# A change to a kernel

A Trainium2 kernel in Tile. Each change is traced through the code before it is run; then its result is given, and at the end why.

## The inputs

The reference program's inputs, by name, type and shape:

~~~text
x: float32 [4, 1024, 256]
ctx_1024: float32 [4, 77, 256]
L0_xattn_Wq: float32 [256, 1024]
L0_xattn_bq: float32 [1024]
L0_xattn_Wk: float32 [256, 1024]
L0_xattn_bk: float32 [1024]
L0_xattn_Wv: float32 [256, 1024]
L0_xattn_bv: float32 [1024]
L0_xattn_Wo: float32 [1024, 256]
L0_xattn_bo: float32 [256]
L0_xattn_gamma: float32 [256]
L0_xattn_beta: float32 [256]
L0_ffn_Wg: float32 [256, 32]
L0_ffn_W1: float32 [32, 256, 128]
L0_ffn_W2: float32 [32, 128, 256]
L0_ffn_W3: float32 [32, 256, 128]
L0_ffn_Ws1: float32 [256, 256]
L0_ffn_Ws2: float32 [256, 256]
L0_ffn_Ws3: float32 [256, 256]
~~~

## The kernel

This version passes the check below. Parts that the changes do not touch are left out, as marked.

~~~python
from contextlib import ExitStack, contextmanager
import concourse.bass as bass
import concourse.tile as tile
from concourse import mybir
from concourse.bass import ds
from concourse.masks import make_identity, make_upper_triangular
from concourse._compat import with_exitstack
F32 = mybir.dt.float32
I32 = mybir.dt.int32
U32 = mybir.dt.uint32
AF = mybir.ActivationFunctionType
ALU = mybir.AluOpType
AX = mybir.AxisListType
P = 128
NE = 32
NOSYNC = mybir.DependencyInfo(mybir.DependencyClass.NoSync, mybir.DependencyReason.DATA)
SYNC = mybir.DependencyInfo(mybir.DependencyClass.Sync, mybir.DependencyReason.DATA)
TOPK = 4
LINES = 33
PLACES = LINES * P
AUX = 16
@with_exitstack
# ... lines 23 to 45 left out
):
    nc = tc.nc
    T, D = x.shape
    B, SK, _ = cx.shape
    HD = Wq.shape[1]
    NH, DH = 16, 64
    NM = HD // P
    KC = D // P
    TB = 512
    NB = T // TB
    NC = TB // P
    HS = Ws1.shape[1]
    H = W1.shape[2]
    CAP = 4 * T * TOPK // NE
    NJ = T * TOPK // P + NE
    NA, BA = 48, 5
    NM_ = T * TOPK // P
    BE = 3
    NE_ = NA + NE
    assert BE * TB * TOPK // P + NE <= NE_
    NV = 2 * NE
    RG = 8
    assert BA * TB * TOPK - NE * (P - 1) > (NA - 1) * P
    ROW = D + AUX
    IDX, CODE, WGT, OFF = D, D + TOPK, D + 2 * TOPK, D + 3 * TOPK
    NK = NC * TOPK
    KEYS = NH * SK
    KT = (KEYS + P - 1) // P
    GROUPS = ((0, 6), (6, 11), (11, 16))
    const = ctx.enter_context(tc.tile_pool(name="const", bufs=1))
    dram = ctx.enter_context(tc.tile_pool(name="dram", bufs=1, space=bass.MemoryType.DRAM))
    ps = ctx.enter_context(tc.tile_pool(name="ps", bufs=8, space=bass.MemoryType.PSUM))
    xr = dram.tile([NE * PLACES + P, ROW], F32, tag="xr", name="xr")
    ys = dram.tile([T * TOPK + NJ * P, D], F32, tag="ys", name="ys")
    def bank(name):
        return ps.tile([P, 512], F32, tag="bank", name=name)
    ident = const.tile([P, P], F32, name="ident")
    make_identity(nc, ident)
    tri = const.tile([P, P], F32, name="tri")
    make_upper_triangular(nc, tri, diag=False)
    ones = const.tile([P, P], F32, name="ones")
    nc.gpsimd.memset(ones, 1.0)
    neg_half = const.tile([P, NC], F32, name="neg_half")
    nc.gpsimd.memset(neg_half, -0.5)
    iota_e = const.tile([P, NE], F32, name="iota_e")
    nc.gpsimd.iota(iota_e, [[1, NE]], base=0, channel_multiplier=0, allow_small_or_imprecise_dtypes=True)
    iota_j = const.tile([NV, NJ - NA], F32, name="iota_j")
    nc.gpsimd.iota(iota_j, [[1, NJ - NA]], base=0, channel_multiplier=0, allow_small_or_imprecise_dtypes=True)
    iota_c = const.tile([P, T * TOPK // P], F32, name="iota_c")
    nc.gpsimd.iota(
# ... lines 96 to 98 left out
        channel_multiplier=TOPK,
        allow_small_or_imprecise_dtypes=True,
    )
    iota_p = const.tile([P, 1], F32, name="iota_p")
    nc.gpsimd.iota(iota_p, [[0, 1]], base=0, channel_multiplier=1, allow_small_or_imprecise_dtypes=True)
    first_e = const.tile([NV, 1], F32, name="first_e")
    number = const.tile([NV, 1], F32, name="number")
    later = const.tile([NV, 1], F32, name="later")
    for i in range(2):
        half = slice(i * NE, (i + 1) * NE)
        for dst, base, step in ((first_e, -NE * PLACES, PLACES), (number, 0, 1)):
            nc.gpsimd.iota(
                dst[half],
                [[0, 1]],
                base=base,
                channel_multiplier=step,
                allow_small_or_imprecise_dtypes=True,
            )
        nc.gpsimd.memset(later[half], float(i))
    y0 = [const.tile([P, NC, D], F32, name=f"y0_{b}") for b in range(NB)]
    none = y0[NB - 1].rearrange("p c d -> p (c d)")[:, :ROW]
    nc.gpsimd.memset(none, 0.0)
    nc.gpsimd.memset(none[:, IDX : IDX + TOPK], -1.0)
    nc.gpsimd.memset(none[:, OFF : OFF + 1], 1.0)
    behind = const.tile([P, NJ - NA], F32, name="behind")
    nc.gpsimd.iota(
        behind,
        [[P, NJ - NA]],
# ... lines 127 to 130 left out
    xnd = dram.tile([NB, P, KC, TB], F32, tag="xnd", name="xnd")
    scatters, early, sents = [], [], []
    late_stack, att_stack, bw_stack = ExitStack(), ExitStack(), ExitStack()
    shx = ctx.enter_context(tc.tile_pool(name="shx", bufs=1))
    rt = ctx.enter_context(tc.tile_pool(name="rt", bufs=3, side="right"))
    sm = ctx.enter_context(tc.tile_pool(name="sm", bufs=4, side="right"))
    late = late_stack.enter_context(tc.tile_pool(name="late", bufs=1, side="right"))
    bw = bw_stack.enter_context(tc.tile_pool(name="bw", bufs=1, reuse_waits="tile"))
    gamma_b = late.tile([P, D], F32, name="gamma_b")
    beta_b = late.tile([P, D], F32, name="beta_b")
    wg = late.tile([P, KC, NE], F32, name="wg")
    EW = KC * 2 * H + D
    SEQ = KC * KEYS + KT * D
    we = bw.tile([P, NE * EW], F32, name="we")
# ... lines 145 to 148 left out
    def load_experts(e0, e1, part):
        if part < 4:
            k, i = part // 2, part % 2
            src = (W1, W3)[i][e0:e1, k * P : (k + 1) * P, :].rearrange("e p h -> p e h")
            nc.sync.dma_start(experts[:, e0:e1, (2 * k + i) * H : (2 * k + i + 1) * H], src)
        else:
            nc.sync.dma_start(experts[:, e0:e1, KC * 2 * H :], W2[e0:e1].rearrange("e h d -> h e d"))
# ... lines 156 to 163 left out
    def load(blk):
        nc.sync.dma_start(y0[blk], x[blk * TB : (blk + 1) * TB, :].rearrange("(c p) d -> p c d", p=P))
        return y0[blk]
    def halves(b, k):
        f = KC * HD // 2 // k
        return [y0[b + i].rearrange("p c d -> p (c d)").rearrange("p (k f) -> p k f", f=f) for i in range(2)]
    runs = {}
    @contextmanager
    def as_written():
        block = nc.cur_bb.bb
        if block is not runs.get(None):
            runs.clear()
            runs[None] = block
        n0 = len(block.instructions)
        yield
        assert nc.cur_bb.bb is block
        kinds = {i.name: "row" for i in scatters} | {i.name: "result" for i in sents}
        for i in block.instructions[n0:]:
            kind = kinds.get(i.name)
            before, run, of = runs.get(i.engine, ([], [], None))
            if kind is None or kind != of:
                before, run = run, []
            for name in before:
                tc.add_manual_dep(i, name, NOSYNC, reason="as written")
            runs[i.engine] = before, run + [i.name], kind
    def rstd_of(mv, eps, name):
        ve = sm.tile([P, NC], F32, tag="ve", name=f"ve_{name}")
        nc.gpsimd.tensor_scalar_add(ve, mv[:, :, 1], eps)
        rs = sm.tile([P, NC], F32, tag="rs", name=f"rs_{name}")
        nc.gpsimd.tensor_tensor(rs, ve, neg_half, ALU.pow)
        return rs
    def stats(mv, c, src, name):
        st = sm.tile([P, nc.vector.BN_STATS_DIM], F32, tag="st", name=f"st_{name}")
        nc.vector.bn_stats(st, src)
        nc.vector.bn_aggr(mv[:, c, :], st)
    def shift(mv, rs, name):
        sh = sm.tile([P, NC], F32, tag="sh", name=f"sh_{name}")
        nc.vector.scalar_tensor_tensor(sh, mv[:, :, 0], -1.0, rs, ALU.mult, ALU.mult)
        return sh
    def normal(dst, src, rs, sh, c):
        nc.scalar.activation(dst, src, AF.Identity, bias=sh[:, c : c + 1], scale=rs[:, c : c + 1])
    def means(name):
        return sm.tile([P, NC, 2], F32, tag="mv", name=f"mv_{name}", bufs=6)
    xts, qbs, qTs, mvs, probs, sums, pTs, xns, xnTs, lgs, ohs, tops, rows, hTs, pfs = ({} for _ in range(15))
    cums = {0: late.tile([P, NC, NE], F32, tag="cum", name="cum_0", bufs=2)}
    nc.gpsimd.memset(cums[0][:, 0, :], 0.0)
    NT = NB * NC
    sxs, sgs = {}, {}
    ws13 = shx.tile([P, KC, 2, HS], F32, name="ws13")
    ws2 = shx.tile([P, HS // P, D], F32, name="ws2")
    def measure_in(blk):
        mvs[blk, 1] = means(f"1_{blk}")
        for c in range(NC):
            stats(mvs[blk, 1], c, xts[blk][:, c, :], f"1_{blk}_{c}")
    def scale_in(blk):
        mv = mvs.pop((blk, 1))
        mvs[blk, 1] = mv, rstd_of(mv, 1e-5, f"1_{blk}")
    def norm_in(blk):
        xt = xts[blk]
        mv, rs = mvs.pop((blk, 1))
        sh = shift(mv, rs, f"1_{blk}")
        qb = late.tile([P, NC, D], F32, tag="qb", name=f"qb_{blk}", bufs=3)
        for c in range(NC):
            normal(qb[:, c, :], xt[:, c, :], rs, sh, c)
        qbs[blk] = qb
        mvs[blk] = means(f"2_{blk}")
    def keep(blk, c0, c1):
        for c in range(c0, c1):
            nc.vector.tensor_tensor(y0[blk][:, c, :], xts[blk][:, c, :], beta_b, ALU.add)
    def turn_in(blk):
        qb = qbs[blk]
        qT = wkp.tile([P, KC, TB], F32, tag="qT", name=f"qT_{blk}")
        for k in range(KC):
            pt = bank(f"pqT_{blk}_{k}")
            for c in range(NC):
                nc.tensor.transpose(pt[:, c * P : (c + 1) * P], qb[:, c, k * P : (k + 1) * P], ident)
            nc.scalar.copy(qT[:, k, :], pt)
        qTs[blk] = qT
    def bias_in(blk):
        nc.gpsimd.memset(qTs[blk][0:1, 0, :], 1.0)
    def scores(t, g):
        b, blk, o = t * P // (T // B), t // NC, t % NC * P
        h0, h1 = GROUPS[g]
        if g == 0:
            p = wkp.tile([P, NH, SK], F32, tag="p", name=f"p_{t}")
            su = sm.tile([P, NH], F32, tag="su", name=f"su_{t}", bufs=2)
            mx = sm.tile([P, NH], F32, tag="mx", name=f"mx_{t}", bufs=2)
# ... lines 251 to 264 left out
    def soften(t, g, sv):
        h0, h1 = GROUPS[g]
        su, mx = sums[t]
        for h in range(h0, h1):
            nc.scalar.activation(
                probs[t][:, h, :],
                sv[:, h - h0, :],
                AF.Exp,
                bias=mx[:, h : h + 1],
                accum_out=su[:, h : h + 1],
            )
    def invert(t):
        su, _ = sums[t]
        nc.vector.reciprocal(su, su)
    def divide(t):
        p, (su, _) = probs[t], sums.pop(t)
        for h0, h1 in GROUPS:
            nc.gpsimd.tensor_tensor(
                p[:, h0:h1, :],
                p[:, h0:h1, :],
                su[:, h0:h1].unsqueeze(2).to_broadcast([P, h1 - h0, SK]),
                ALU.mult,
            )
    def turn_p(t, i):
        p = probs[t].rearrange("p h s -> p (h s)")
        if i == 0:
            pTs[t] = wkp.tile([P, KT, P], F32, tag="pT", name=f"pT_{t}")
# ... lines 292 to 308 left out
    def output(t):
        b = t * P // (T // B)
        pT = pTs.pop(t)
        po = bank(f"po_{t}")
        for i in range(KT):
            n = min(P, KEYS - i * P)
            nc.tensor.matmul(
                po[:, :D], pT[:n, i, :], vo[b][:n, i, :], start=(i == 0), stop=(i == KT - 1)
            )
        return po
    def residual(t, po):
        blk, c = t // NC, t % NC
        qb = qbs[blk]
        nc.vector.tensor_tensor(qb[:, c, :], po[:, :D], qb[:, c, :], ALU.add)
        stats(mvs[blk], c, qb[:, c, :], f"2_{t}")
    def measure_out(blk, c0, c1):
        mv = mvs[blk]
        ve = sm.tile([P, NC], F32, tag="ve", name=f"ve_2_{blk}_{c0}")
        nc.gpsimd.tensor_scalar_add(ve[:, c0:c1], mv[:, c0:c1, 1], 1e-3)
        if c0 == 0:
            mvs[blk, 2] = sm.tile([P, NC], F32, tag="rs2", name=f"rs_2_{blk}", bufs=2)
        nc.gpsimd.tensor_tensor(mvs[blk, 2][:, c0:c1], ve[:, c0:c1], neg_half[:, c0:c1], ALU.pow)
# ... lines 331 to 344 left out
    def measure_ffn(blk):
        mv = mvs.pop((blk, 3))
        mvs[blk, 3] = mv, rstd_of(mv, 1e-5, f"3_{blk}")
    def norm_ffn(blk):
        y = y0[blk]
        mv3, rs3 = mvs.pop((blk, 3))
        sh = shift(mv3, rs3, f"3_{blk}")
        xn = rt.tile([P, NC, ROW], F32, tag="xn", name=f"xn_{blk}")
        for c in range(NC):
            normal(xn[:, c, :D], y[:, c, :], rs3, sh, c)
        xns[blk] = xn
    def turn_ffn(blk):
        xn = xns[blk]
        xnT = lt2.tile([P, KC, TB], F32, tag="xnT", name=f"xnT_{blk}", bufs=2)
# ... lines 359 to 382 left out
    def turn_gate(blk):
        pr = sm.tile([P, NC, NE], F32, tag="pr", name=f"pr_{blk}", bufs=2)
        flat = pr.rearrange("p c e -> p (c e)")
        nc.scalar.copy(flat, lgs.pop(blk)[:, :P])
        lt = bank(f"lt_{blk}")
        nc.tensor.transpose(lt[:, :P], flat, ident)
        lgs[blk] = lt, pr
    def chances(blk):
        lt, pr = lgs.pop(blk)
        lv = lt[:, : NC * NE].rearrange("p (c e) -> p c e", e=NE)
        mx = sm.tile([P, NC], F32, tag="rmx", name=f"rmx_{blk}", bufs=2)
        nc.vector.tensor_reduce(mx, lv, AX.X, ALU.max)
        nc.vector.tensor_tensor(pr, lv, mx.unsqueeze(2).to_broadcast([P, NC, NE]), ALU.subtract)
        lgs[blk] = pr
    def powers(blk):
        nc.scalar.activation(lgs[blk], lgs[blk], AF.Exp)
    def choose(blk):
        pr = lgs.pop(blk)
        su = sm.tile([P, NC], F32, tag="rsu", name=f"rsu_{blk}", bufs=2)
        top = sm.tile([P, NC, 8], F32, tag="top", name=f"top_{blk}", bufs=2)
        ti = sm.tile([P, NC, 8], U32, tag="ti", name=f"ti_{blk}", bufs=2)
        for c in range(NC):
            nc.vector.max(top[:, c, :], pr[:, c, :])
            nc.vector.max_index(ti[:, c, :], top[:, c, :], pr[:, c, :])
        nc.vector.tensor_reduce(su, pr, AX.X, ALU.add)
        nc.vector.reciprocal(su, su)
        wt = sm.tile([P, NC, TOPK], F32, tag="wt", name=f"wt_{blk}", bufs=2)
        nc.vector.tensor_tensor(
            wt, top[:, :, :TOPK], su.unsqueeze(2).to_broadcast([P, NC, TOPK]), ALU.mult
        )
        idx = sm.tile([P, NK], F32, tag="idx", name=f"idx_{blk}", bufs=2)
        nc.vector.tensor_copy(idx.rearrange("p (c k) -> p c k", k=TOPK), ti[:, :, :TOPK])
        tops[blk] = wt, idx
    def mark(blk):
        _, idx = tops[blk]
        oh = lt2.tile([P, NK, NE], F32, tag="oh", name=f"oh_{blk}")
        nc.vector.tensor_tensor(
            oh,
            iota_e.unsqueeze(1).to_broadcast([P, NK, NE]),
            idx.unsqueeze(2).to_broadcast([P, NK, NE]),
            ALU.is_equal,
        )
        mask = sm.tile([P, NC, NE], F32, tag="mask", name=f"mask_{blk}", bufs=2)
        nc.vector.tensor_reduce(mask, oh.rearrange("p (c k) e -> p c e k", k=TOPK), AX.X, ALU.add)
        cums[blk + 1] = late.tile([P, NC, NE], F32, tag="cum", name=f"cum_{blk + 1}", bufs=2)
        for c in range(NC):
            to = cums[blk][:, c + 1, :] if c < NC - 1 else cums[blk + 1][:, 0, :]
            nc.vector.tensor_tensor(to, cums[blk][:, c, :], mask[:, c, :], ALU.add)
        ohs[blk] = oh, mask
    def count(blk):
        _, mask = ohs[blk]
        pf = bank(f"pf_{blk}")
        for w, m in ((tri, mask), (ones, cums.pop(blk))):
            nc.tensor.matmul(
                pf[:, : NC * NE], w, m.rearrange("p c e -> p (c e)"), start=(w is tri), stop=(w is ones)
            )
        pfs[blk] = pf
    def place(blk):
        oh, _ = ohs.pop(blk)
        (wt, idx), xn = tops.pop(blk), xns[blk]
        pos = sm.tile([P, NK], F32, tag="pos", name=f"pos_{blk}", bufs=2)
        pf = pfs.pop(blk)
        fours = [a.rearrange("p (c k) -> p c k", k=TOPK) for a in (idx, iota_c[:, blk * NK : (blk + 1) * NK], pos)]
        nc.gpsimd.tensor_copy(xn[:, :, IDX : IDX + TOPK], fours[0])
        nc.gpsimd.tensor_copy(xn[:, :, CODE : CODE + TOPK], fours[1])
        nc.gpsimd.memset(xn[:, :, OFF:], 0.0)
        oh4 = oh.rearrange("p (c k) e -> p c k e", k=TOPK)
        nc.vector.tensor_tensor(
            oh4,
            oh4,
            pf[:, : NC * NE].rearrange("p (c e) -> p c e", e=NE).unsqueeze(2).to_broadcast([P, NC, TOPK, NE]),
            ALU.mult,
        )
        nc.vector.tensor_reduce(pos, oh, AX.X, ALU.add)
        row = sm.tile([P, NK], I32, tag="row", name=f"row_{blk}", bufs=2)
        nc.vector.scalar_tensor_tensor(row, idx, float(PLACES), pos, ALU.mult, ALU.add)
        nc.vector.scalar_tensor_tensor(
            xn[:, :, WGT : WGT + TOPK], fours[2], float(CAP), wt, ALU.is_lt, ALU.mult
        )
        rows[blk] = row
    def send(blk, i0, i1):
        row, xn = rows[blk], xns[blk]
        for i in range(i0, i1):
# ... lines 466 to 480 left out
    def fetch_shared(blk, engine):
        sxs[blk] = sxp.tile([P, KC, TB], F32, tag="sx", name=f"sx_{blk}")
        engine.dma_start(sxs[blk], xnd[blk])
    def shared_in(blk, f, act):
        if f == 0:
            hTs[blk] = hs.tile([P, HS // P, TB], F32, tag="hT", name=f"hT_{blk}")
        xnT = sxs[blk]
        ph = [bank(f"ph{i}_{blk}_{f}") for i in range(2)]
        for i in range(2):
            for k in range(KC):
                nc.tensor.matmul(
                    ph[i],
                    ws13[:, k, i, f * P : (f + 1) * P],
                    xnT[:, k, :],
                    start=(k == 0),
                    stop=(k == KC - 1),
                )
        sg = hs.tile([P, TB], F32, tag="sg", name=f"sg_{blk}_{f}", bufs=2)
        nc.scalar.activation(sg, ph[0], act, scale=0.5 if act == AF.Tanh else 1.0)
        sgs[blk, f] = sg, ph, act
    def shared_mid(blk, f):
        sg, ph, act = sgs.pop((blk, f))
        if act == AF.Silu:
            nc.vector.tensor_tensor(hTs[blk][:, f, :], ph[1], sg, ALU.mult)
        else:
            nc.vector.scalar_tensor_tensor(sg, sg, 1.0, ph[0], ALU.add, ALU.mult)
            nc.vector.scalar_tensor_tensor(hTs[blk][:, f, :], sg, 0.5, ph[1], ALU.mult, ALU.mult)
    def shared_out(blk):
        hT = hTs[blk]
        for c2 in range(NC // 2):
            pz = bank(f"pz_{blk}_{c2}")
            for c in range(2):
                for f in range(HS // P):
                    nc.tensor.matmul(
                        pz[:, c * D : (c + 1) * D],
                        hT[:, f, (2 * c2 + c) * P : (2 * c2 + c + 1) * P],
                        ws2[:, f, :],
                        start=(f == 0),
                        stop=(f == HS // P - 1),
                    )
            sgs[blk, 2 + c2] = pz
    def shared_add(blk, then=None):
        for c2 in range(NC // 2):
            pz = sgs.pop((blk, 2 + c2))
            yv = y0[blk][:, 2 * c2 : 2 * c2 + 2, :].rearrange("p c d -> p (c d)")
            nc.vector.tensor_tensor(yv, pz, yv, ALU.add)
            if then:
                then(2 * blk + c2)
    pairs = {}
    def pairs_of(which, blk, pool=sm):
        pairs[which] = pool.tile([P, 2, NE], F32, tag=f"pairs_{which}", name=f"pairs_{which}", bufs=1)
        nc.vector.tensor_copy(pairs[which], cums[blk][:, 0, :].unsqueeze(1).to_broadcast([P, 2, NE]))
    with tc.tile_pool(name="prep", bufs=1) as prep:
        c_sb = prep.tile([P, NM, D], F32, tag="cw", name="c_sb")[:SK, :B, :]
        nc.sync.dma_start(c_sb, cx.rearrange("b s d -> s b d"))
        brows = prep.tile([NM + KC, P], F32, name="brows")
# ... lines 537 to 539 left out
        QF = HD // 4
# ... lines 541 to 548 left out
        bk_s = prep.tile([P, NM], F32, name="bk_s")
        nc.scalar.dma_start(bk_s, bk)
        bq_s = prep.tile([P, NM], F32, name="bq_s")
# ... lines 552 to 556 left out
        wq = prep.tile([P, KC, HD], F32, name="wq")
# ... lines 558 to 561 left out
        def headed(w, bias, name):
            dst = prep.tile([P, NM, B * SK], F32, tag="kv", name=name)
# ... lines 564 to 596 left out
        with as_written():
            cT = prep.tile([P, KC, B * SK], F32, name="cT")
# ... lines 599 to 605 left out
            bvo_s = prep.tile([P, NM + KC], F32, name="bvo_s")
# ... lines 607 to 636 left out
            wqT = prep.tile([P, NM, D], F32, tag="cw", name="wqT")
# ... lines 638 to 659 left out
    wkp = att_stack.enter_context(tc.tile_pool(name="wkp", bufs=2))
    lt2 = late_stack.enter_context(tc.tile_pool(name="late2", bufs=1, side="right"))
# ... lines 662 to 664 left out
    with as_written():
        for t in range(NT):
# ... lines 667 to 712 left out
            if c == 2 and ahead:
                turn_in(blk + 1)
            if c == 0 and ahead:
                measure_in(blk + 1)
            if c == 1 and old >= 0:
                choose(old)
            if c == 2 and old >= 0:
                mark(old)
            if c == 2 and old + 1 in (BE, BA):
                pairs_of("e" if old + 1 == BE else "a", old + 1)
            if c == 3 and old >= 0:
                place(old)
            invert(t)
            divide(t)
            if c == 1 and ahead:
                norm_in(blk + 1)
            if c == 3 and ffn >= 0:
                norm_ffn(ffn)
            if c == 3:
# ... lines 732 to 741 left out
        sxs[0] = late.tile([P, NC, D], F32, tag="qb", name="sx_0", bufs=3)
# ... lines 743 to 746 left out
        def sends(n):
            for blk, i in left[:n]:
                send(blk, i, i + 1)
            del left[:n]
# ... lines 751 to 769 left out
    hs = hs_stack.enter_context(tc.tile_pool(name="hs", bufs=1))
    tb = hs_stack.enter_context(tc.tile_pool(name="tb", bufs=1))
    tabs = {}
    e_col = tb.tile([NV, P], F32, name="e_col")
    k_a = tb.tile([NV, 1], F32, name="k_a")
    c_e = tb.tile([NV, 1], F32, name="c_e")
    tri_in = tb.tile([NV, NV], F32, name="tri_in")
    same = tb.tile([NV, 2, NE], F32, tag="t1", name="same")
    def tables(which, n):
        def small(name, dt=F32):
            return tb.tile([NV, 1], dt, tag=name, name=f"{name}_{which}")
        def wide(name, p=NV, dt=F32):
            return tb.tile([p, n], dt, tag=f"{name}_{which}" if p != NV else name, name=f"{name}_{which}")
        first = which == "a"
        def counted(src, up, dst):
            p_cnt = bank(f"p_cnt_{src}")
            nc.tensor.matmul(
                p_cnt[:NV, 0:1], pairs[src].rearrange("p i e -> p (i e)"), ones[:, 0:1], start=True, stop=True
            )
            n_up = small("n_up", I32)
            nc.vector.tensor_scalar_add(n_up, p_cnt[:NV, 0:1], float(up))
            n_sh = small("n_sh", I32)
            nc.vector.tensor_single_scalar(n_sh, n_up, 7, op=ALU.logical_shift_right)
            nc.vector.tensor_copy(dst, n_sh)
            return p_cnt
        nt, off, all_ = small("nt"), small("off"), small("all")
        if first:
            counted("e", P - 1, c_e)
            counted("a", 0, all_)
            nc.vector.tensor_scalar(e_col, ones[:NV, :], number, None, ALU.mult)
            nc.vector.tensor_tensor(tri_in, tri[:NV, :NV], ident[:NV, :NV], ALU.add)
            for i in range(2):
                nc.vector.tensor_tensor(same[:, i, :], ident[:NV, :NE], ident[:NV, NE:NV], ALU.add)
            m = small("m")
            nc.vector.tensor_tensor(m, all_, c_e, ALU.min)
            nc.vector.scalar_tensor_tensor(nt, m, -2.0, all_, ALU.mult, ALU.add)
            nc.vector.scalar_tensor_tensor(nt, nt, later, m, ALU.mult, ALU.add)
            nc.vector.tensor_tensor(off, m, later, ALU.mult)
        else:
            p_cnt = counted("z", P - 1, all_)
            most, mid, m = small("most"), small("mid"), small("m")
            nc.vector.tensor_scalar(most, p_cnt[:NV, 0:1], -float(P), 0.0, ALU.add, ALU.max)
            nc.vector.tensor_tensor(mid, c_e, k_a, ALU.max)
            nc.vector.tensor_tensor(m, mid, k_a, ALU.subtract)
            nc.vector.tensor_tensor(nt, all_, mid, ALU.subtract)
            nc.vector.tensor_tensor(nt, nt, m, ALU.subtract)
            nc.vector.scalar_tensor_tensor(nt, nt, later, m, ALU.mult, ALU.add)
            nc.vector.scalar_tensor_tensor(off, m, later, k_a, ALU.mult, ALU.add)
        yield
        p_end = bank(f"p_end_{which}")
        nc.tensor.matmul(p_end[:NV, 0:1], tri_in, nt, start=True, stop=True)
        end, start, base = small("end"), small("start"), small("base")
        nc.vector.tensor_copy(end, p_end[:NV, 0:1])
        nc.vector.tensor_tensor(start, end, nt, ALU.subtract)
        if first:
            nc.vector.tensor_scalar(start, start, float(NA), None, ALU.min)
# ... lines 826 to 833 left out
        oj, t1, t2 = wide("oj"), wide("t1"), wide("t2")
# ... lines 835 to 860 left out
        if not first:
            p_n = bank("p_n")
            nc.tensor.matmul(p_n[0:1, 0:1], nt, ones[:NV, 0:1], start=True, stop=True)
            n_i = tb.tile([1, 1], I32, name="n_i")
            nc.vector.tensor_scalar(n_i, p_n[0:1, 0:1], float(RG - 1 + NA - NM_), 0.0, ALU.add, ALU.max)
            n_more = tb.tile([1, 1], I32, name="n_more")
# ... lines 867 to 919 left out
    sxp = ctx.enter_context(tc.tile_pool(name="sxp", bufs=3, side="right"))
    def registers(table, j0, engine, most):
        _, vals = nc.values_load_multi_w_load_instructions(
            table[0:1, j0 : j0 + RG],
            engines=[engine],
            min_val=0,
            max_val=most,
            skip_runtime_bounds_check_because="whole numbers by their making",
        )
        return vals
    bp_stack = ExitStack()
    bp = bp_stack.enter_context(tc.tile_pool(name="bp", bufs=2, reuse_waits="tile"))
    ev, groups = [], {}
    def table(j):
        return (*tabs["a"], j) if j < NA else (*tabs["z"], j - NA)
    def fetch(j):
        g = bp.tile([P, RG, ROW], F32, tag="g", name=f"g_{j}")
        r_tab, e_tab, _, _, jt = table(j)
        for i, r in enumerate(registers(r_tab, jt, mybir.EngineType.SP, NE * PLACES)):
            got = nc.sync.dma_start(g[:, i, :], xr[ds(r, P), :])
            for x in early if j < NA else scatters:
                tc.add_manual_dep(got.ins, x.name, SYNC, reason="reads what was scattered")
            if j < NA:
                tc.declare_no_dep(got.ins, group="lates", reason="distinct rows")
                tc.add_to_no_dep_group("firsts", got.ins)
        ev.extend(registers(e_tab, jt, mybir.EngineType.PE, NE - 1))
        groups[j // RG] = [g]
    def find(j, step):
# ... lines 948 to 950 left out
        if step == 0:
            eq = bp.tile([P, RG, TOPK], F32, tag="eq", name=f"eq_{j}")
# ... lines 953 to 959 left out
            if again is not None:
                none_ = bp.tile([P, RG], F32, tag="none_", name=f"none_{j}")
                nc.vector.tensor_tensor(none_, g[:, :, OFF], again[:, jt : jt + RG], ALU.max)
                n[2] = none_
        elif step == 1:
            cw = bp.tile([P, RG, 2, TOPK], F32, tag="cw", name=f"cw_{j}")
# ... lines 966 to 971 left out
            own = bp.tile([P, RG, 2], F32, tag="own", name=f"own_{j}")
            nc.vector.tensor_reduce(own, cw, AX.X, ALU.add)
            n.append(own)
        else:
            place_ = bp.tile([P, RG], I32, tag="place", name=f"place_{j}")
            if n[2] is None:
                nc.vector.tensor_copy(place_, n[3][:, :, 0])
            else:
                far = bp.tile([P, RG], F32, tag="far", name=f"far_{j}")
# ... lines 981 to 984 left out
    def expert_in(j, _):
        g = groups[j // RG][0]
        pt = bank(f"pgT_{j}")
        for k in range(KC):
            nc.tensor.transpose(pt[:, k * P : (k + 1) * P], g[:, j % RG, k * P : (k + 1) * P], ident)
        gT = bp.tile([P, KC, P], F32, tag="gT", name=f"gT_{j}")
        nc.vector.tensor_copy(gT.rearrange("p k t -> p (k t)"), pt[:, :D])
        return gT
    def expert_mid(j, gT):
# ... lines 994 to 1002 left out
        h = bp.tile([P, H], F32, tag="h", name=f"h_{j}")
# ... lines 1004 to 1006 left out
    def expert_turn(j, h):
        pt = bank(f"phT_{j}")
        nc.tensor.transpose(pt[:, :P], h, ident)
        hT = bp.tile([P, P], F32, tag="ehT", name=f"ehT_{j}")
        nc.scalar.copy(hT, pt[:, :P])
        return hT
    def expert_out(j, hT):
        if j == NE_:
            assert len(sents) == j
            early_results.extend(sents)
        py = bank(f"py_{j}")
        nc.tensor.matmul(py[:, :D], hT, we[:, ds(ev[j] * EW + KC * 2 * H, D)], start=True, stop=True)
        y = bp.tile([P, D], F32, tag="y", name=f"y_{j}", bufs=6)
        own, place_ = groups[j // RG][3:]
        i = j % RG
        if j < NE_:
            nc.vector.tensor_scalar(y, py[:, :D], own[:, i, 1:2], None, ALU.mult)
        else:
            nc.scalar.activation(y, py[:, :D], AF.Identity, scale=own[:, i, 1:2])
        sent = nc.gpsimd.indirect_dma_start(
            out=ys,
            out_offset=bass.IndirectOffsetOnAxis(ap=place_[:, i : i + 1], axis=0),
            in_=y,
            in_offset=None,
        )
        tc.declare_no_dep(sent.ins, group="results", reason="distinct places")
        tc.add_to_no_dep_group("results", sent.ins)
        if j >= NE_:
            tc.declare_no_dep(sent.ins, group="takes", reason="distinct places")
            tc.add_to_no_dep_group("later results", sent.ins)
        sents.append(sent.ins)
    ysp = ys[: T * TOPK, :].rearrange("(b p k) d -> b p k d", p=P, k=TOPK)
    early_results, taken, adds = [], {}, []
    def take(i):
        g = rt.tile([P, NC, ROW], F32, tag="xn", name=f"gx_{i}")
        g = g.rearrange("p c r -> p (c r)")[:, : TOPK * D].rearrange("p (k d) -> p k d", k=TOPK)
        got = nc.sync.dma_start(g, ysp[i])
        for x in early_results:
            tc.add_manual_dep(got.ins, x.name, SYNC, reason="reads what was scattered")
        tc.declare_no_dep(got.ins, group="later results", reason="distinct places")
        tc.add_to_no_dep_group("takes", got.ins)
        taken[i] = g
    def add_taken(i, step):
        g, yv = taken[i], y0[i // NC][:, i % NC, :]
        if step == 0:
            nc.vector.tensor_tensor(g[:, :2, :], g[:, :2, :], g[:, 2:, :], ALU.add)
        else:
            nc.vector.tensor_tensor(yv, yv, g[:, step - 1, :], ALU.add)
        if step == TOPK // 2 and i + 3 < BE * NC:
            take(i + 3)
    HC = NC // 2
    def store(hb, engine=nc.scalar):
        blk, c0 = hb // 2, hb % 2 * HC
        r0 = hb * HC * P
        engine.dma_start(
            out[r0 : r0 + HC * P, :].rearrange("(c p) d -> p c d", p=P), y0[blk][:, c0 : c0 + HC, :]
        )
    steps = [expert_in, expert_mid, expert_turn, expert_out]
    made = {}
    adds = [(i, step) for i in range(BE * NC) for step in range(1 + TOPK // 2)]
    with as_written():
        fetch(0)
        fetch_shared(1, nc.sync)
        for j in range(NM_ + len(steps)):
            if j % RG == 1 and j + RG - 1 <= NM_:
                fetch(j + RG - 1)
            if j in (4 * RG + 4, 5 * RG + 4, 6 * RG + 4):
# ... lines 1074 to 1083 left out
            for blk, j0 in ((1, 3), (2, NM_)):
# ... lines 1085 to 1089 left out
                if j == j0 + 2:
                    shared_mid(blk, 1)
            if j == 6:
                shared_out(1)
            if j == 7:
                shared_add(1)
            if NE_ + 8 <= j < NM_:
                for i, step in adds[:1]:
                    add_taken(i, step)
                    if step == TOPK // 2 and i % HC == 0 and HC <= i <= 2 * NC:
                        store(i // HC - 1, nc.sync)
                del adds[:1]
            if j < NM_ and j % RG in (0, 1, 2):
                find(j // RG * RG, j % RG)
            if j == NM_ - 2 * RG:
                more = {
                    e: nc.values_load(
# ... lines 1107 to 1113 left out
                }
                tc.switch_hint(more, (NJ - NM_) // RG + 1, label="more")
            if j == NM_ + 2:
                fetch_shared(5, nc.scalar)
    assert not adds
    ahead = groups[NM_ // RG][0]
    for n in tc.Switch(more, (NJ - NM_) // RG + 1, hint="more"):
        end = NM_ + n * RG
        groups.clear(), made.clear()
        groups[NM_ // RG] = [ahead]
        del ev[NM_ + RG :]
        with as_written():
            for j in range(NM_, end + len(steps)):
                if j % RG == 1 and j + RG - 1 < end:
                    fetch(j + RG - 1)
                for i, step in enumerate(steps):
                    jj = j - i
                    if NM_ <= jj < end:
                        made[jj, i + 1] = step(jj, made.pop((jj, i), None))
                if j < end and j % RG in (0, 1, 2):
                    find(j // RG * RG, j % RG)
                if j == end:
                    shared_out(2)
                if j == end + 1:
                    shared_add(2)
    bp_stack.close()
    hs_stack.close()
    bw_stack.close()
    hs = ctx.enter_context(tc.tile_pool(name="hs2", bufs=2))
    tl = ctx.enter_context(tc.tile_pool(name="tl", bufs=10))
    ysk = ys[: T * TOPK, :].rearrange("(b c p k) d -> b p c k d", c=HC, p=P, k=TOPK)
    def gather(hb):
        blk, c0 = hb // 2, hb % 2 * HC
        g = tl.tile([P, HC, TOPK, D], F32, tag="gy", name=f"gy_{hb}")
        got = nc.sync.dma_start(g, ysk[hb])
        for x in sents:
            tc.add_manual_dep(got.ins, x.name, SYNC, reason="reads what was scattered")
        return hb, g
    def gathered(hb, g):
        blk, c0 = hb // 2, hb % 2 * HC
        y = y0[blk][:, c0 : c0 + HC, :]
        nc.vector.tensor_tensor(g[:, :, :2, :], g[:, :, :2, :], g[:, :, 2:, :], ALU.add)
        nc.vector.tensor_tensor(y, y, g[:, :, 0, :], ALU.add)
        nc.vector.tensor_tensor(y, y, g[:, :, 1, :], ALU.add)
    with as_written():
        come = {hb: gather(hb) for hb in (12, 13, 6, 7, 14, 15, 8, 9, 10, 11)}
        shared_in(3, 0, AF.Silu)
        shared_in(3, 1, AF.Silu)
        shared_mid(3, 0)
        store(4)
        shared_mid(3, 1)
        shared_in(4, 0, AF.Silu)
        store(5)
        shared_out(3)
        gathered(*come[12])
        shared_mid(4, 0)
        shared_in(4, 1, AF.Silu)
        shared_add(3)
        gathered(*come[13])
        shared_mid(4, 1)
        store(12)
        store(13)
        shared_in(5, 0, AF.Silu)
        shared_out(4)
        gathered(*come[6])
        shared_mid(5, 0)
        shared_in(5, 1, AF.Silu)
        gathered(*come[7])
        shared_add(4)
        shared_mid(5, 1)
        store(6)
        store(7)
        shared_out(5)
        for hb in (14, 15, 8, 9):
            gathered(*come[hb])
            store(hb)
        gathered(*come[10])
        gathered(*come[11])
        shared_add(5, store)
_OUT = ((4, 1024, 256), "float32")
def kernel(**inputs):
    import numpy as _np
    import concourse.bacc as _bacc
    import concourse.tile as _tile
    from concourse import mybir as _mybir
    from concourse.bass_utils import run_bass_kernel_spmd as _run
    given = {k: _np.asarray(a) for k, a in inputs.items()}
    att, ffn = "L0_xattn_", "L0_ffn_"
    def columns(a):
        return a.reshape(-1, P).T
    laid = {
        "x": given["x"].reshape(-1, given["x"].shape[-1]),
        "ctx": given["ctx_1024"],
        "Wq": given[att + "Wq"],
        "bq": columns(given[att + "bq"]),
        "Wk": given[att + "Wk"],
        "bk": columns(given[att + "bk"]),
        "Wv": given[att + "Wv"],
        "bv": given[att + "bv"].reshape(1, -1),
        "Wo": given[att + "Wo"],
        "bo": given[att + "bo"],
        "gamma": given[att + "gamma"],
        "beta": given[att + "beta"],
        "Wg": given[ffn + "Wg"],
        "W1": given[ffn + "W1"],
        "W2": given[ffn + "W2"],
        "W3": given[ffn + "W3"],
        "Ws1": given[ffn + "Ws1"],
        "Ws2": given[ffn + "Ws2"],
        "Ws3": given[ffn + "Ws3"],
    }
    nc = _bacc.Bacc("TRN2", target_bir_lowering=False, num_devices=1)
    arrays, args = {}, []
    for name, a in laid.items():
        a = _np.ascontiguousarray(a)
        arrays[f"in_{name}"] = a
        args.append(nc.dram_tensor(f"in_{name}", a.shape, _mybir.dt.from_np(a.dtype), kind="ExternalInput").ap())
    shape, dtype = _OUT
    o = nc.dram_tensor(
        "out_0", (shape[0] * shape[1], shape[2]), _mybir.dt.from_np(_np.dtype(dtype)), kind="ExternalOutput"
    )
    args.append(o.ap())
    with _tile.TileContext(nc) as tc:
        kernel_body(tc, *args)
    r = _run(nc, [arrays], core_ids=[0])
    return r.results[0]["out_0"].reshape(shape)
~~~

## The check

Each version is built for the chip and then run in the instruction-level simulator with its race detector on. The run must end, and the outputs must be finite and agree with the reference within bounds. A version can fail by a data race, a semaphore race, a deadlock, NaN or inf, wrong values, a read of memory that it has not written, or a refusal by the build. The simulator fills memory that was never written with NaN and refuses most reads of bytes that still belong to an earlier tile. Tile gives a tile its slot at its first write; tiles of one tag take their slots in the order in which the code first writes them, while other ready work may be reordered; a deadlock over slots is found when the kernel is built.

## Change 1, to the kernel above

~~~diff
--- before.py
+++ after.py
@@ -60,10 +60,11 @@
     NJ = T * TOPK // P + NE
     NA, BA = 48, 5
     NM_ = T * TOPK // P
-    BE = 3
+    BE, BM = 3, NB - 2
     NE_ = NA + NE
-    assert BE * TB * TOPK // P + NE <= NE_
-    NV = 2 * NE
+    assert BE * TB * TOPK // P + NE <= NE_ and BM * TB * TOPK // P + NE <= NM_
+    NR = 3
+    NV = NR * NE
     RG = 8
     assert BA * TB * TOPK - NE * (P - 1) > (NA - 1) * P
     ROW = D + AUX
@@ -103,18 +104,16 @@
     nc.gpsimd.iota(iota_p, [[0, 1]], base=0, channel_multiplier=1, allow_small_or_imprecise_dtypes=True)
     first_e = const.tile([NV, 1], F32, name="first_e")
     number = const.tile([NV, 1], F32, name="number")
-    later = const.tile([NV, 1], F32, name="later")
-    for i in range(2):
-        half = slice(i * NE, (i + 1) * NE)
+    for i in range(NR):
+        run = slice(i * NE, (i + 1) * NE)
         for dst, base, step in ((first_e, -NE * PLACES, PLACES), (number, 0, 1)):
             nc.gpsimd.iota(
-                dst[half],
+                dst[run],
                 [[0, 1]],
                 base=base,
                 channel_multiplier=step,
                 allow_small_or_imprecise_dtypes=True,
             )
-        nc.gpsimd.memset(later[half], float(i))
     y0 = [const.tile([P, NC, D], F32, name=f"y0_{b}") for b in range(NB)]
     none = y0[NB - 1].rearrange("p c d -> p (c d)")[:, :ROW]
     nc.gpsimd.memset(none, 0.0)
@@ -422,7 +421,7 @@
             idx.unsqueeze(2).to_broadcast([P, NK, NE]),
             ALU.is_equal,
         )
-        mask = sm.tile([P, NC, NE], F32, tag="mask", name=f"mask_{blk}", bufs=2)
+        mask = sm.tile([P, NC, NE], F32, tag="mask", name=f"mask_{blk}", bufs=1)
         nc.vector.tensor_reduce(mask, oh.rearrange("p (c k) e -> p c e k", k=TOPK), AX.X, ALU.add)
         cums[blk + 1] = late.tile([P, NC, NE], F32, tag="cum", name=f"cum_{blk + 1}", bufs=2)
         for c in range(NC):
@@ -526,10 +525,12 @@
             nc.vector.tensor_tensor(yv, pz, yv, ALU.add)
             if then:
                 then(2 * blk + c2)
+    bounds = sm.tile([P, NR + 1, NE], F32, tag="bounds", name="bounds", bufs=1)
+    nc.gpsimd.memset(bounds, 0.0)
     pairs = {}
     def pairs_of(which, blk, pool=sm):
-        pairs[which] = pool.tile([P, 2, NE], F32, tag=f"pairs_{which}", name=f"pairs_{which}", bufs=1)
-        nc.vector.tensor_copy(pairs[which], cums[blk][:, 0, :].unsqueeze(1).to_broadcast([P, 2, NE]))
+        pairs[which] = pool.tile([P, NR, NE], F32, tag=f"pairs_{which}", name=f"pairs_{which}", bufs=1)
+        nc.vector.tensor_copy(pairs[which], cums[blk][:, 0, :].unsqueeze(1).to_broadcast([P, NR, NE]))
     with tc.tile_pool(name="prep", bufs=1) as prep:
         c_sb = prep.tile([P, NM, D], F32, tag="cw", name="c_sb")[:SK, :B, :]
         nc.sync.dma_start(c_sb, cx.rearrange("b s d -> s b d"))
@@ -718,8 +719,10 @@
                 choose(old)
             if c == 2 and old >= 0:
                 mark(old)
-            if c == 2 and old + 1 in (BE, BA):
-                pairs_of("e" if old + 1 == BE else "a", old + 1)
+            if c == 2 and old + 1 in (BE, BM):
+                nc.vector.tensor_copy(bounds[:, (BE, BM).index(old + 1) + 1, :], cums[old + 1][:, 0, :])
+            if c == 2 and old + 1 == BA:
+                pairs_of("a", BA)
             if c == 3 and old >= 0:
                 place(old)
             invert(t)
@@ -772,19 +775,19 @@
     tabs = {}
     e_col = tb.tile([NV, P], F32, name="e_col")
     k_a = tb.tile([NV, 1], F32, name="k_a")
-    c_e = tb.tile([NV, 1], F32, name="c_e")
+    lo, hi = (tb.tile([NV, 1], F32, name=n) for n in ("lo", "hi"))
     tri_in = tb.tile([NV, NV], F32, name="tri_in")
-    same = tb.tile([NV, 2, NE], F32, tag="t1", name="same")
+    same = tb.tile([NV, NR, NE], F32, tag="t1", name="same")
     def tables(which, n):
         def small(name, dt=F32):
             return tb.tile([NV, 1], dt, tag=name, name=f"{name}_{which}")
         def wide(name, p=NV, dt=F32):
             return tb.tile([p, n], dt, tag=f"{name}_{which}" if p != NV else name, name=f"{name}_{which}")
         first = which == "a"
-        def counted(src, up, dst):
-            p_cnt = bank(f"p_cnt_{src}")
+        def counted(name, of, up, dst):
+            p_cnt = bank(f"p_cnt_{name}")
             nc.tensor.matmul(
-                p_cnt[:NV, 0:1], pairs[src].rearrange("p i e -> p (i e)"), ones[:, 0:1], start=True, stop=True
+                p_cnt[:NV, 0:1], of.rearrange("p i e -> p (i e)"), ones[:, 0:1], start=True, stop=True
             )
             n_up = small("n_up", I32)
             nc.vector.tensor_scalar_add(n_up, p_cnt[:NV, 0:1], float(up))
@@ -793,28 +796,28 @@
             nc.vector.tensor_copy(dst, n_sh)
             return p_cnt
         nt, off, all_ = small("nt"), small("off"), small("all")
+        till = small("till")
         if first:
-            counted("e", P - 1, c_e)
-            counted("a", 0, all_)
+            counted("lo", bounds[:, :NR, :], P - 1, lo)
+            counted("hi", bounds[:, 1:, :], P - 1, hi)
+            nc.vector.memset(hi[(NR - 1) * NE :], float(T))
+            counted("a", pairs["a"], 0, all_)
             nc.vector.tensor_scalar(e_col, ones[:NV, :], number, None, ALU.mult)
             nc.vector.tensor_tensor(tri_in, tri[:NV, :NV], ident[:NV, :NV], ALU.add)
-            for i in range(2):
-                nc.vector.tensor_tensor(same[:, i, :], ident[:NV, :NE], ident[:NV, NE:NV], ALU.add)
-            m = small("m")
-            nc.vector.tensor_tensor(m, all_, c_e, ALU.min)
-            nc.vector.scalar_tensor_tensor(nt, m, -2.0, all_, ALU.mult, ALU.add)
-            nc.vector.scalar_tensor_tensor(nt, nt, later, m, ALU.mult, ALU.add)
-            nc.vector.tensor_tensor(off, m, later, ALU.mult)
+            nc.vector.tensor_tensor(same[:, 0, :], ident[:NV, :NE], ident[:NV, NE : 2 * NE], ALU.add)
+            nc.vector.tensor_tensor(same[:, 0, :], same[:, 0, :], ident[:NV, 2 * NE : NV], ALU.add)
+            for i in range(1, NR):
+                nc.vector.tensor_copy(same[:, i, :], same[:, 0, :])
+            nc.vector.tensor_tensor(off, lo, all_, ALU.min)
+            nc.vector.tensor_tensor(till, hi, all_, ALU.min)
         else:
-            p_cnt = counted("z", P - 1, all_)
-            most, mid, m = small("most"), small("mid"), small("m")
+            p_cnt = counted("z", pairs["z"], P - 1, all_)
+            most = small("most")
             nc.vector.tensor_scalar(most, p_cnt[:NV, 0:1], -float(P), 0.0, ALU.add, ALU.max)
-            nc.vector.tensor_tensor(mid, c_e, k_a, ALU.max)
-            nc.vector.tensor_tensor(m, mid, k_a, ALU.subtract)
-            nc.vector.tensor_tensor(nt, all_, mid, ALU.subtract)
-            nc.vector.tensor_tensor(nt, nt, m, ALU.subtract)
-            nc.vector.scalar_tensor_tensor(nt, nt, later, m, ALU.mult, ALU.add)
-            nc.vector.scalar_tensor_tensor(off, m, later, k_a, ALU.mult, ALU.add)
+            nc.vector.tensor_tensor(off, lo, k_a, ALU.max)
+            nc.vector.tensor_tensor(till, hi, all_, ALU.min)
+            nc.vector.tensor_tensor(till, till, k_a, ALU.max)
+        nc.vector.tensor_tensor(nt, till, off, ALU.subtract)
         yield
         p_end = bank(f"p_end_{which}")
         nc.tensor.matmul(p_end[:NV, 0:1], tri_in, nt, start=True, stop=True)
@@ -1011,9 +1014,9 @@
         nc.scalar.copy(hT, pt[:, :P])
         return hT
     def expert_out(j, hT):
-        if j == NE_:
+        if j in (NE_, NM_) and j not in upto:
             assert len(sents) == j
-            early_results.extend(sents)
+            upto[j] = list(sents)
         py = bank(f"py_{j}")
         nc.tensor.matmul(py[:, :D], hT, we[:, ds(ev[j] * EW + KC * 2 * H, D)], start=True, stop=True)
         y = bp.tile([P, D], F32, tag="y", name=f"y_{j}", bufs=6)
@@ -1031,28 +1034,33 @@
         )
         tc.declare_no_dep(sent.ins, group="results", reason="distinct places")
         tc.add_to_no_dep_group("results", sent.ins)
-        if j >= NE_:
-            tc.declare_no_dep(sent.ins, group="takes", reason="distinct places")
-            tc.add_to_no_dep_group("later results", sent.ins)
+        for j0 in (NE_, NM_):
+            if j >= j0:
+                tc.declare_no_dep(sent.ins, group=f"takes {j0}", reason="distinct places")
+                tc.add_to_no_dep_group(f"results {j0}", sent.ins)
         sents.append(sent.ins)
     ysp = ys[: T * TOPK, :].rearrange("(b p k) d -> b p k d", p=P, k=TOPK)
-    early_results, taken, adds = [], {}, []
+    upto, taken = {}, {}
     def take(i):
         g = rt.tile([P, NC, ROW], F32, tag="xn", name=f"gx_{i}")
         g = g.rearrange("p c r -> p (c r)")[:, : TOPK * D].rearrange("p (k d) -> p k d", k=TOPK)
         got = nc.sync.dma_start(g, ysp[i])
-        for x in early_results:
+        j0 = NE_ if i < BE * NC else NM_
+        if j0 not in upto:
+            assert len(sents) == j0
+            upto[j0] = list(sents)
+        for x in upto[j0]:
             tc.add_manual_dep(got.ins, x.name, SYNC, reason="reads what was scattered")
-        tc.declare_no_dep(got.ins, group="later results", reason="distinct places")
-        tc.add_to_no_dep_group("takes", got.ins)
+        tc.declare_no_dep(got.ins, group=f"results {j0}", reason="distinct places")
+        tc.add_to_no_dep_group(f"takes {j0}", got.ins)
         taken[i] = g
-    def add_taken(i, step):
+    def add_taken(i, step, end):
         g, yv = taken[i], y0[i // NC][:, i % NC, :]
         if step == 0:
             nc.vector.tensor_tensor(g[:, :2, :], g[:, :2, :], g[:, 2:, :], ALU.add)
         else:
             nc.vector.tensor_tensor(yv, yv, g[:, step - 1, :], ALU.add)
-        if step == TOPK // 2 and i + 3 < BE * NC:
+        if step == TOPK // 2 and i + 3 < end:
             take(i + 3)
     HC = NC // 2
     def store(hb, engine=nc.scalar):
@@ -1063,7 +1071,10 @@
         )
     steps = [expert_in, expert_mid, expert_turn, expert_out]
     made = {}
-    adds = [(i, step) for i in range(BE * NC) for step in range(1 + TOPK // 2)]
+    BL = BM - 1
+    adds, adds_l = (
+        [(i, step) for i in range(i0 * NC, i1 * NC) for step in range(1 + TOPK // 2)] for i0, i1 in ((0, BE), (BE, BL))
+    )
     with as_written():
         fetch(0)
         fetch_shared(1, nc.sync)
@@ -1095,7 +1106,7 @@
                 shared_add(1)
             if NE_ + 8 <= j < NM_:
                 for i, step in adds[:1]:
-                    add_taken(i, step)
+                    add_taken(i, step, BE * NC)
                     if step == TOPK // 2 and i % HC == 0 and HC <= i <= 2 * NC:
                         store(i // HC - 1, nc.sync)
                 del adds[:1]
@@ -1115,11 +1126,15 @@
                 tc.switch_hint(more, (NJ - NM_) // RG + 1, label="more")
             if j == NM_ + 2:
                 fetch_shared(5, nc.scalar)
+            if j == NM_ + 3:
+                for i in range(3):
+                    take(BE * NC + i)
     assert not adds
     ahead = groups[NM_ // RG][0]
     for n in tc.Switch(more, (NJ - NM_) // RG + 1, hint="more"):
         end = NM_ + n * RG
         groups.clear(), made.clear()
+        adds = list(adds_l)
         groups[NM_ // RG] = [ahead]
         del ev[NM_ + RG :]
         with as_written():
@@ -1136,11 +1151,17 @@
                     shared_out(2)
                 if j == end + 1:
                     shared_add(2)
+                if j >= NM_ + 3:
+                    for i, step in adds[: 1 + j % 2]:
+                        add_taken(i, step, BL * NC)
+                    del adds[: 1 + j % 2]
+            for i, step in adds:
+                add_taken(i, step, BL * NC)
     bp_stack.close()
     hs_stack.close()
     bw_stack.close()
     hs = ctx.enter_context(tc.tile_pool(name="hs2", bufs=2))
-    tl = ctx.enter_context(tc.tile_pool(name="tl", bufs=10))
+    tl = ctx.enter_context(tc.tile_pool(name="tl", bufs=6))
     ysk = ys[: T * TOPK, :].rearrange("(b c p k) d -> b p c k d", c=HC, p=P, k=TOPK)
     def gather(hb):
         blk, c0 = hb // 2, hb % 2 * HC
@@ -1156,7 +1177,7 @@
         nc.vector.tensor_tensor(y, y, g[:, :, 0, :], ALU.add)
         nc.vector.tensor_tensor(y, y, g[:, :, 1, :], ALU.add)
     with as_written():
-        come = {hb: gather(hb) for hb in (12, 13, 6, 7, 14, 15, 8, 9, 10, 11)}
+        come = {hb: gather(hb) for hb in (12, 13, 14, 15, 10, 11)}
         shared_in(3, 0, AF.Silu)
         shared_in(3, 1, AF.Silu)
         shared_mid(3, 0)
@@ -1165,31 +1186,31 @@
         shared_in(4, 0, AF.Silu)
         store(5)
         shared_out(3)
-        gathered(*come[12])
         shared_mid(4, 0)
         shared_in(4, 1, AF.Silu)
         shared_add(3)
-        gathered(*come[13])
+        gathered(*come[12])
         shared_mid(4, 1)
+        store(6)
+        store(7)
         store(12)
-        store(13)
         shared_in(5, 0, AF.Silu)
         shared_out(4)
-        gathered(*come[6])
+        gathered(*come[13])
         shared_mid(5, 0)
         shared_in(5, 1, AF.Silu)
-        gathered(*come[7])
+        gathered(*come[14])
+        shared_mid(5, 1)
         shared_add(4)
-        shared_mid(5, 1)
-        store(6)
-        store(7)
+        store(13)
+        store(8)
+        store(9)
+        store(14)
         shared_out(5)
-        for hb in (14, 15, 8, 9):
+        for hb in (10, 11, 15):
             gathered(*come[hb])
-            store(hb)
-        gathered(*come[10])
-        gathered(*come[11])
         shared_add(5, store)
+        store(15)
 _OUT = ((4, 1024, 256), "float32")
 def kernel(**inputs):
     import numpy as _np
~~~

### Trace

1. Hunks, in order.
 - Constants: BM = 6, NR = 3, NV = 96 and a second assert.
 - `first_e` and `number` cover 96 partitions; `later` goes.
 - `mask` drops to one slot.
 - `bounds` [128, 4, 32] is new in `sm`, cleared on GpSimd; `pairs` widen to three copies.
 - The main loop copies `cums` into `bounds` at old+1 = 3 and 6; `pairs_e` goes.
 - `tables`: `lo`, `hi`, `till`; `same` has three parts; `nt = till - off`.
 - `expert_out`/`take`: snapshots `upto[80]` and `upto[128]`, and no-dep groups per j0.
 - `adds_l` for i = 12 to 19; three takes at j = 131; the rest inside the Switch.
 - Tail: `tl` 10 to 6 slots, six gathers, stores reordered.

2. Asserts. T = 4096, NB = 8, NM_ = 128, NE_ = 80. 3·512·4/128 + 32 = 80 ≤ 80, and 6·16 + 32 = 128 ≤ 128. Both hold.

3. Constants on 96 partitions. `run` starts at 0, 32 and 64, each writing 32 partitions of both tiles with the same bases, so all 96 are written. The printed readers of `later` are all removed; lines 826 to 833 and 835 to 860 are left out and are not guessed at.

4. Does one `mask` slot deadlock? `mark(b)` writes it and `count(b)` reads it. The call of `count` is left out. `oh` has tag "oh" in `lt2`, a pool with `bufs=1`, and `mark` writes `oh` before `mask`. `place(b)` reads `oh` and pops `pfs`, which `count(b)` sets. As `oh` already has one slot, `place(b)`, and so `count(b)`, comes before `mark(b+1)`. The single mask slot is free whenever `oh` is.

5. `bounds`. Row 0 stays at the memset's zero; rows 1 and 2 get `cums[3]` and `cums[6]`, each just written by `mark(old)` at the same c == 2 and not yet popped by `count`. Row 3 stays zero. Is old = 5 reached in the loop? The definition of `old` is left out. The lag would have to be at most two blocks; the printed `old + 1 == BA` copy needs old = 4 only, so it does not settle this. An unreached row 2 would give wrong tables; nothing printed shows that. This stays a residual doubt.

6. Space in `sm`, per partition: mask -512, bounds +512, pairs_e -256, pairs_a +128. The sum falls by 128 bytes. In `tb`, `tri_in` grows 128 bytes; `lo`, `hi` and `till` replace `c_e`, `mid` and `m`; `same` takes 384 bytes in tag "t1", shared with a wide tile of up to 112·4 = 448. The growth is small and the total cannot be formed.

7. Operands in `counted`. `bounds[:, :3, :]` and `bounds[:, 1:, :]` are contiguous runs of 96 floats, so the rearrange is legal; lhsT is [128, 96] and the output is 96 partitions of one bank. `hi[64:]` starts at a quadrant, and the memset follows the `tensor_copy` into `hi`. The uninitialised-looking third part of `hi` counts the zero row 3 and is then overwritten by 4096. The inputs of each VectorE op here start at partition 0, so the Trainium skill's rule on two SBUF inputs in different quadrants is not touched.

8. Arithmetic of "a". With n3, n6 the counts: lo = (0, ⌈n3/128⌉, ⌈n6/128⌉), hi = (⌈n3/128⌉, ⌈n6/128⌉, 4096), all = ⌊n5/128⌋. Clamping makes the three runs partition [0, all]. Run 3 is empty, because ⌊n5/128⌋ ≤ ⌈n6/128⌉. `same[q, i, e]` is one where q mod 32 = e, the sum of three identity blocks copied three times, so a product with it sums an expert over its runs. Every expert's taken tiles form a prefix, since run 1 of all experts precedes run 2.

9. Arithmetic of "z". Run 1 spans k_a to max(min(hi, all), k_a); run 2 starts at max(lo, k_a). If k_a passes lo of run 2, run 1 has zero tiles. `nt` cannot be negative, as lo ≤ min(hi, all) for final counts. Together the runs cover [k_a, all].

10. Do blocks 0 to 2 finish before tile 80? If "a" holds run 2 tiles, each expert has at most one run 1 tile left (⌈n3/128⌉ - ⌊n5/128⌋ ≤ 1): 48 + 32 = 80. Otherwise run 1 is at most 79 tiles. Do blocks 0 to 5 finish before 128? Σ⌈n6/128⌉ ≤ 96 + 31.75, so at most 127 tiles, and "a" has no run 3 tile. The claim "distinct places" for tiles from 128 against rows of blocks 3 and 4 holds.

11. `take` at j = 131. The loop runs j = 0 to 131. expert_out(127) falls at j = 130, so `len(sents) == 128` at j = 131, given that the left-out step loop stops at NM_. `upto[128]` is set there. Inside the Switch, expert_out(128) finds 128 in `upto` and skips the assert. Takes with i ≥ 12 have SYNC edges to all 128 scatters, and the no-dep group "results 128" contains only j ≥ 128. Scatters 80 to 127 keep their ordinary dependencies with these takes. The Trainium skill says DMAs are ordered by completion semaphore only; the SYNC edges supply it.

12. Slots of `xn`, three. The 36 early adds run one per j from 88 and end at j = 123, so gx_9 to gx_11 are released before gx_12 to gx_14 are written. In a case, j = 131 does two steps, 132 one, and so on; add (12, 2) comes before take(15). The limit is 20: the last take is 19, from i = 16. Case 0 has only j = 131, and the trailing loop empties the list. `adds = list(adds_l)` restores it per case.

13. gx_12 is written outside and its slot reused inside each case, while later cases also read it. Does this wedge the build? `ahead` is the nearest shape: case 3 fetches g_136 and g_144 with two "g" slots, so g_144 takes the slot of `ahead`, which case 4 reads too. That mechanism works there, though `bp` carries `reuse_waits="tile"` and `rt` does not. The printed lines do not show what that option changes, so this is a doubt but not a finding.

14. Queue cycles in the Switch. On SP, take(15) waits for VectorE's adds of gx_12; those need only gx_12's DMA, issued before the Switch. A later fetch sits behind it, and the find that needs this fetch comes after those adds in VectorE order. No cycle forms.

15. Tail. Six gathers fill six slots, each first written once. hb 6 to 9 got their routed sums in the Switch. store(6) and store(7) follow shared_add(3), and store(8) and store(9) follow shared_add(4). Stores 12, 13 and 14 each follow their `gathered`; 10 and 11 are gathered before `shared_add(5, store)`; 15 is last. Each is stored once. PSUM: pz_4 two banks, ph_5_0 two, ph_5_1 two, so six of eight. `hT_5` reuses the slot of `hT_3`, read by shared_out(3) earlier.

16. Weighing. No certain fault was met. The riskiest new access is the read of `ysp[i]` for i = 12 to 19 beside scatters from tile 128 on; `for x in upto[j0]` with the assert BM·16 + 32 ≤ NM_ closes it. What remains is the slot reuse across cases and the unseen `old`. The forecast is a pass.

Verdict before the run: it passes the check (chance of passing: 75 in 100).

### Result

The version deadlocked.

~~~text
DeadlockException: Deadlock detected!
Tile gx_15_8588 (needed by I-8589, InstDMACopy from kernel.py::1047) is waiting for a slot of tag 'xn' of pool 'rt' (bufs=3); all of that tag's slots are held by gx_12_8566, gx_13_8568, gx_14_8570.
If the tiles on a line above must be live at the same time, raise bufs= for their tag or give some of them another tag.
  line 1257, in kernel: with _tile.TileContext(nc) as tc:
~~~

## Trying a fix

The message says that `gx_15` wants one of the three `xn` slots of `rt` while `gx_12`, `gx_13` and `gx_14` hold them. Step 13 raised this reuse as a doubt and let it go. The new block at `j == NM_ + 3` takes 12 to 14 once, before `tc.Switch`. Each of the five cases restores `adds` from `adds_l` and reads these tiles, and each calls `take(15)` after `add_taken(12, 2)`. So the last uses of `gx_12` stand in the last case, while the first case already needs its slot; likely the slot is kept for those uses. A repair must end each tile's uses in the case that reuses its slot. Taking 12 to 14 inside each case does so without more slots. `ahead` has a similar shape and passed before.

~~~diff
--- before.py
+++ after.py
@@ -1127,7 +1127,4 @@
             if j == NM_ + 2:
                 fetch_shared(5, nc.scalar)
-            if j == NM_ + 3:
-                for i in range(3):
-                    take(BE * NC + i)
     assert not adds
     ahead = groups[NM_ // RG][0]
@@ -1139,4 +1136,6 @@
         del ev[NM_ + RG :]
         with as_written():
+            for i in range(3):
+                take(BE * NC + i)
             for j in range(NM_, end + len(steps)):
                 if j % RG == 1 and j + RG - 1 < end:
~~~

Each case now writes `gx_12` to `gx_19` and ends all their uses itself, so a slot passes on in code order, as the `bank` slots do in the cases. `gx_9` to `gx_11` are used last at j = 123. In the first case `len(sents)` is still 128, so `upto[128]` is right. No tile or byte is added. The risk is an ordering or table fault that the build's deadlock hid, such as the unseen `old`. Chance of passing: 79 in 100.

The patched version passed the check.

The run confirms the patch for the check; it was not run on a chip. It cures the fault, since each case's tiles now end in that case. It gives up issuing takes 12 to 14 before the Switch; the rest of the change stays. "No tile or byte is added" is half true: the three takes are traced once in each of five cases, fifteen tiles instead of three, though slots and bytes stay. `ahead` needed no mending. The try's "A repair must end each tile's uses in the case that reuses its slot" is too strict: the message also names more slots or another tag, and neither was run. That `len(sents)` is 128 when the first case starts rests on the step calls of the main loop, which are left out; the assert in `take` held in the run.

## Why change 1 failed

Tile frees a slot by a release that depends on all accessors of its tile, wherever in the code they stand. That rule comes from how Tile works; the message shows its effect. Before the change no case took a tile of tag "xn": every take, with i below 12, and all of its adds lay in the main loop, as `assert not adds` confirms, so no such tile was read in several cases.

On a chip. The build stops while the instructions are being ordered, so no program exists and nothing reaches a chip.

The trace in hindsight. Step 13 reached the place: "gx_12 is written outside and its slot reused inside each case, while later cases also read it." It then set it aside by analogy with `ahead`. That analogy closed nothing. Its count differs: `ahead` holds one of the two "g" slots, so g_136 and g_144, each read in its own case alone, can follow one another in the other slot, while gx_12 to gx_14 hold all three of theirs. Nothing printed shows step 13's claim that g_144 takes the slot of `ahead`.

Step 14 carries the false assumption: take(15) "waits for VectorE's adds of gx_12", taken to mean those of its own case. Step 12's statement that the reset "restores it per case" is true of the list, but `taken[12]` to `taken[14]` were not renewed; the patched version renews them. Counting held slots against `bufs=3` at the first case's take(15) would have shown the deadlock. Step 16 ranked this as a remaining doubt and forecast a pass. The other remaining doubt, whether old = 5 is reached, brought no failure in the passing run.

To carry over. A tile written before a Switch is released only after its readers in every case that reads it. Where such tiles hold every slot of a tag, check whether a case first-writes another tile of that tag: that write can have no slot.
